# A change to a kernel

A Trainium2 kernel in Tile for eight cores. Each change is traced through the code before it is run; then its result is given, and at the end why.

## The inputs

From the reference program:

~~~python
kernel_name = 'mk_adaln_d1_jaxref_r4_824275'
~~~

The reference program's inputs, by name, type and shape, before any split over the cores:

~~~text
L0_attn_x: bfloat16 [8, 512, 256]
L0_attn_W_attn: bfloat16 [256, 768]
L0_attn_b_attn: bfloat16 [768]
L0_attn_W_proj: bfloat16 [256, 256]
L0_attn_b_proj: bfloat16 [256]
L0_attn_bias_table: bfloat16 [32, 16]
L0_ffn_Wg: bfloat16 [8, 256]
L0_ffn_W1: bfloat16 [8, 512, 256]
L0_ffn_b1: bfloat16 [8, 512]
L0_ffn_A1: bfloat16 [8, 16, 256]
L0_ffn_B1: bfloat16 [8, 512, 16]
L0_ffn_W2: bfloat16 [8, 256, 512]
L0_ffn_b2: bfloat16 [8, 256]
L0_ffn_A2: bfloat16 [8, 16, 512]
L0_ffn_B2: bfloat16 [8, 256, 16]
L0_ffn_W3: bfloat16 [8, 512, 256]
L0_ffn_b3: bfloat16 [8, 512]
L0_ffn_A3: bfloat16 [8, 16, 256]
L0_ffn_B3: bfloat16 [8, 512, 16]
L0_c: bfloat16 [8, 256]
L0_wmod: bfloat16 [256, 1536]
~~~

## The kernel

This version passes the check below. Lines that stand in the diff are not repeated here, as marked.

~~~python
import math
import numpy as np
import concourse.bass as bass
from concourse import mybir
from concourse.kernels.custom_comms.operand import DstId, remote_transfer
from concourse.libnrt import PhysicalAddress, get_dma_mask_from_physical, logical_to_physical_core_id
_AX = ("core_a", "core_b", "hbm")
F32 = mybir.dt.float32
FR = mybir.dt.float32r
BF = mybir.dt.bfloat16
U32 = mybir.dt.uint32
AF = mybir.ActivationFunctionType
ALU = mybir.AluOpType
T = 512
NE = 8
GROUPS = [list(range(8))]
def input_shard_spec():
    s = {"L0_attn_x": (_AX, None, None), "L0_c": (_AX, None)}
    for n in ("W1", "A1", "B1", "W2", "A2", "B2", "W3", "A3", "B3"):
        s["L0_ffn_" + n] = (_AX, None, None)
    return s
def _bucket_diff():
    d = np.arange(384) - 127
    rp = np.maximum(d, 0)
    big = 16 + (np.log(np.maximum(rp, 1).astype(np.float32) / 16) / math.log(8) * 16).astype(np.int32)
    b = np.where(rp < 16, rp, np.minimum(big, 31))
    m = np.zeros((32, 384), np.float32)
    m[b, np.arange(384)] = 1.0
    m[31] -= 1.0
    return m
def kernel(tc, ins, outs):
    nc = tc.nc
    V, S, G, PE, SP = nc.vector, nc.scalar, nc.gpsimd, nc.tensor, nc.sync
# ... lines 34 to 54 stand in the diff
            return PS.tile([128, 512], F32, name="y", tag="y")
        def ps_m():
            return PS.tile([128, 512], F32, name="m", tag="m")
        def ct(shape, dt, name):
            return C.tile(shape, dt, name=name)
        att_pool = tc.sbuf_pool(name="att", bufs=1)
# ... lines 61 to 108 stand in the diff
        b2 = ct([8, 256], BF, "b2")
# ... lines 110 to 131 stand in the diff
            rs = ct([128, 4], F32, name + "rs")
            for tb in range(4):
                V.bn_stats(out=st[:, tb, :], in_=src[:, tb, :])
                V.bn_aggr(out=mv[:, tb, :], in_=st[:, tb, :])
            V.tensor_scalar(rs[:], mv[:, :, 1], 1e-5, None, ALU.add)
# ... lines 137 to 147 stand in the diff
        V.reciprocal(sg[:], sg[:])
        sl = ct([128, 2], F32, "sl")
        V.tensor_tensor(sl[:], sg[:], c_sb[:], ALU.mult)
# ... lines 151 to 192 stand in the diff
        S.activation(bex[:], bps[0:16, 0:384], AF.Exp)
        V.memset(bex[:, 0:127], 0.0)
        SP.dma_start(out=vec_d[:, :], in_=bex[:])
        E = at([128, 16, 256], F32, "E")
        base = vec_d[:, :]
# ... lines 198 to 242 stand in the diff
        lbT = at([16, 1280], BF, "lbT")
        V.tensor_copy(lbT[:], btp[:, 0:1280])
        mine = at([128, 3072], BF, "mine")
        for wi, (w, off) in enumerate(((w1, 0), (w3, 1))):
            for k in range(2):
                p = ps_m()
                for hb in range(4):
                    PE.matmul(p[:, 128 * hb:128 * hb + 128], w[:, hb, 128 * k:128 * k + 128], idb[:],
                              start=(hb == 0), stop=False, skip_group_check=True)
                PE.matmul(p[:], la[:, 256 * wi + 128 * k:256 * wi + 128 * k + 128], lbT[:, 512 * wi:512 * wi + 512],
                          start=False, stop=True, skip_group_check=True)
                o = mine[:, off * 1024 + 512 * k: off * 1024 + 512 * k + 512]
                (V.tensor_copy if k else S.copy)(o, p[:])
        for hh in range(2):
            p = ps_m()
            for h2 in range(2):
                hb = 2 * hh + h2
                for db in range(2):
                    PE.matmul(p[:, 256 * h2 + 128 * db:256 * h2 + 128 * db + 128], w2[:, db, 128 * hb:128 * hb + 128],
                              idb[:], start=(h2 == 0 and db == 0), stop=False, skip_group_check=True)
                PE.matmul(p[:, 256 * h2:256 * h2 + 256], la[:, 512 + 128 * hb:512 + 128 * hb + 128],
                          lbT[:, 1024:1280], start=False, stop=(h2 == 1), skip_group_check=True)
            (V.tensor_copy if hh else S.copy)(mine[:, 2048 + 512 * hh:2048 + 512 * hh + 512], p[:])
        every = ct([128, 8, 3072], BF, "every")
        with tc.collective(replica_groups=GROUPS, shared_outs=[every[:]], sems=1) as cc:
# ... lines 268 to 273 stand in the diff
        V.tensor_copy(b13c[:], b13p[:, 0:64])
        wgp = PS.tile([128, 1024], BF, name="mb", tag="m")
        for k in range(2):
# ... lines 277 to 375 stand in the diff
        def mt(shape, dt, name):
            return M.tile(shape, dt, name=name)
        mv2, rs2 = layernorm_stats(x1, "l2")
        xn2 = mt([128, 4, 256], F32, "xn2")
        for tb in range(4):
            V.tensor_scalar(xn2[:, tb, :], x1[:, tb, :], mv2[:, tb, 0:1], rs2[:, tb:tb + 1], ALU.subtract, ALU.mult)
# ... lines 382 to 388 stand in the diff
            V.tensor_scalar(h2f[:, k, :], h2p[:, k, :], cb(k), sb_(k), ALU.mult, ALU.add)
            S.activation(h2b[:, k, :], h2p[:, k, :], AF.Identity, scale=cb(k), bias=sb_(k))
        lgp = ps_m()
        for tb in range(4):
            for k in range(2):
                PE.matmul(lgp[:, 8 * tb:8 * tb + 8], h2f[:, k, 128 * tb:128 * tb + 128], wgT[:, k, :],
                          start=(k == 0), stop=(k == 1))
        lg = mt([128, 4, 8], F32, "lg")
        V.tensor_copy(lg[:], lgp[:, 0:32].rearrange("p (a e) -> p a e", a=4))
        m8 = mt([128, 4, 8], F32, "m8")
        i8 = ct([128, 4, 8], U32, "i8")
        for tb in range(4):
            V.max(m8[:, tb, :], lg[:, tb, :])
            V.max_index(i8[:, tb, :], m8[:, tb, :], lg[:, tb, :])
        wgt = ct([128, 4, 2], F32, "wgt")
        V.tensor_tensor(wgt[:, :, 1], m8[:, :, 1], m8[:, :, 0], ALU.subtract)
        S.activation(wgt[:, :, 1], wgt[:, :, 1], AF.Exp)
        V.tensor_scalar(wgt[:, :, 0], wgt[:, :, 1], 1.0, None, ALU.add)
        V.reciprocal(wgt[:, :, 0], wgt[:, :, 0])
        V.tensor_tensor(wgt[:, :, 1], wgt[:, :, 1], wgt[:, :, 0], ALU.mult)
        idx = ct([128, 4, 2], F32, "idx")
        V.tensor_copy(idx[:], i8[:, :, 0:2])
# ... lines 411 to 422 stand in the diff
        for a in range(2):
            p = ps_y()
            for t2 in range(2):
                PE.matmul(p[:, 256 * t2:256 * t2 + 256], gT[:, 128 * (2 * a + t2):128 * (2 * a + t2) + 128], b2[:],
                          start=True, stop=True)
            V.tensor_copy(acc[:, 2 * a:2 * a + 2, :].rearrange("p a d -> p (a d)"), p[:])
        oall = M.tile([128, 8, 1024], BF, name="oall")
        G.memset(oall[:], 0.0)
        for e in range(NE):
            gT_e = M.tile([128, 4, T], BF, name="ge", tag="ge", bufs=2)
            for hb in range(4):
                hp = ps_s()
                for w in range(2):
                    for k in range(2):
                        o = 1024 * w + 512 * k + 128 * hb
                        PE.matmul(hp[:, w, :], every[:, e, o:o + 128], h2b[:, k, :], start=(k == 0), stop=(k == 1))
                a1 = M.tile([128, T], BF, name="a1", tag="a1", bufs=3)
                S.activation(a1[:], hp[:, 0, :], AF.Silu, bias=b13c[:, 4 * e + hb:4 * e + hb + 1])
                V.scalar_tensor_tensor(gT_e[:, hb, :], hp[:, 1, :], b13c[:, 32 + 4 * e + hb:33 + 4 * e + hb], a1[:],
                                       ALU.add, ALU.mult)
            for a in range(2):
                p = (ps_y if a else ps_m)()
                for t2 in range(2):
                    tb = 2 * a + t2
                    for hb in range(4):
                        PE.matmul(p[:, 256 * t2:256 * t2 + 256], gT_e[:, hb, 128 * tb:128 * tb + 128],
                                  every[:, e, 2048 + 256 * hb:2048 + 256 * hb + 256], start=(hb == 0), stop=(hb == 3))
                for t2 in range(2):
                    tb = 2 * a + t2
                    V.scalar_tensor_tensor(acc[:, tb, :], p[:, 256 * t2:256 * t2 + 256], gate[:, tb, e:e + 1],
                                           acc[:, tb, :], ALU.mult, ALU.add)
        o_sb = mt([128, 4, 256], BF, "o_sb")
        ob = o_sb[:].rearrange("p a d -> p (a d)")
        V.tensor_tensor(acc[:], acc[:], gb.unsqueeze(1).broadcast_to((128, 4, 256)), ALU.mult)
        V.tensor_tensor(o_sb[:], acc[:], x1[:], ALU.add)
        NCH = 2
        CW = 1024 // NCH
        with tc.collective(replica_groups=GROUPS, shared_outs=[oall[:]], sems=NCH) as cc:
            for arm in tc.SwitchCoreId([mybir.EngineType.Pool], n=128):
                first = arm.logical - arm.logical % 8
                rank = arm.logical % 8
                src_p = int(arm) % 128
                dst_p = logical_to_physical_core_id(first, arm.node_id_4, trn_type="TRN2")
                pa = PhysicalAddress.from_phys(dst_p)
                mask = get_dma_mask_from_physical(src_p, dst_p)
                for ch in range(NCH):
                    cc.remote_dma_fused([remote_transfer(
                        dst_ids=[DstId(rid=pa.rid, pnc=pa.pnc)], dma_engine_mask=mask, remote_sem=cc.sems[ch].sem,
                        src=ob[:, CW * ch:CW * ch + CW], dst=oall[:, rank, CW * ch:CW * ch + CW])])
                if rank == 0:
                    for ch in range(NCH):
                        tot = sum(bin(get_dma_mask_from_physical(
                            logical_to_physical_core_id(first + r, arm.node_id_4, trn_type="TRN2"), dst_p)).count("1")
                            for r in range(8))
                        cc.wait_inc(cc.sems[ch], tot, acquire=[oall[:, :, CW * ch:CW * ch + CW]])
        for ch in range(NCH):
            for r in range(8):
                (SP if r % 2 else S).dma_start(
# ... lines 481 to 483 stand in the diff
~~~

## The check

Each version is built for the chip and then run in the instruction-level simulator with its race detector on. The run must end, and the outputs must be finite and agree with the reference within bounds. A version can fail by a data race, a semaphore race, a deadlock, NaN or inf, wrong values, a read of memory that it has not written, or a refusal by the build. The simulator fills memory that was never written with NaN and refuses most reads of bytes that still belong to an earlier tile. Tile gives a tile its slot at its first write; tiles of one tag take their slots in the order in which the code first writes them, while other ready work may be reordered; a deadlock over slots is found when the kernel is built.

## Change 1, to the kernel above

~~~diff
--- before.py
+++ after.py
@@ -34,21 +34,21 @@
     I = {k.replace("L0_", ""): v for k, v in ins.items()}
     import ml_dtypes
     oh_d = nc.inline_tensor(_bucket_diff().astype(ml_dtypes.bfloat16), name="c_bucket")
-    idt_np = np.eye(128, dtype=np.float32)
-    id_d = nc.inline_tensor(idt_np, name="c_ident")
-    idb_d = nc.inline_tensor(idt_np.astype(ml_dtypes.bfloat16), name="c_identb")
-    msk_np = np.zeros((128, 8), np.float32)
+    cst_np = np.zeros((128, 144), np.float32)
+    cst_np[:, 0:128] = np.eye(128)
     for p in range(128):
-        msk_np[p, (p // 16) % 2] = 0.25
-        msk_np[p, 4 + p // 32] = 1.0 if p % 32 == 16 else 0.0
-    msk_d = nc.inline_tensor(msk_np, name="c_mask")
-    io_d = nc.inline_tensor(np.tile(np.arange(8, dtype=np.float32), (128, 1)), name="c_iota")
+        cst_np[p, 128 + (p // 16) % 2] = 0.25
+        cst_np[p, 132 + p // 32] = 1.0 if p % 32 == 16 else 0.0
+    cst_np[:, 136:144] = np.arange(8)
+    cst_d = nc.inline_tensor(cst_np, name="c_const")
     vec_d = nc.dram_tensor("vecbias", [16, 384], F32)
+    ET = mybir.EngineType
     with (
         tc.sbuf_pool(name="cst", bufs=1) as C,
         tc.sbuf_pool(name="wrk", bufs=2) as W,
-        tc.psum_pool(name="ps", bufs=2) as PS,
     ):
+        ps_pool = tc.psum_pool(name="ps", bufs=2)
+        PS = ps_pool.__enter__()
         def ps_s():
             return PS.tile([128, 2, 512], F32, name="s", tag="s")
         def ps_y():
@@ -61,48 +61,58 @@
         A = att_pool.__enter__()
         def at(shape, dt, name):
             return A.tile(shape, dt, name=name)
+        S.preload_act_table_set("natural_log_exp_and_others")
+        c_sb = ct([128, 2], BF, "c_sb")
+        S.dma_start(out=c_sb[:], in_=I["c"][0].rearrange("(k p) -> p k", p=128))
         x_sb = ct([128, 4, 256], BF, "x_sb")
         SP.dma_start(out=x_sb[:], in_=I["attn_x"][0].rearrange("(tb p) d -> p tb d", p=128))
-        c_sb = ct([128, 2], BF, "c_sb")
-        S.dma_start(out=c_sb[:], in_=I["c"][0].rearrange("(k p) -> p k", p=128), )
-        idf = ct([128, 128], F32, "idf")
-        SP.dma_start(out=idf[:], in_=id_d[:, :])
-        idb = ct([128, 128], BF, "idb")
-        S.dma_start(out=idb[:], in_=idb_d[:, :])
-        wm = at([128, 2, 1536], BF, "wm")
-        SP.dma_start(out=wm[:], in_=I["wmod"][:, :].rearrange("(k p) o -> p k o", p=128))
         wa = at([128, 2, 768], BF, "wa")
         S.dma_start(out=wa[:], in_=I["attn_W_attn"][:, :].rearrange("(k p) o -> p k o", p=128))
-        msk = ct([128, 8], F32, "msk")
-        SP.dma_start(out=msk[:], in_=msk_d[:, :])
-        ba6 = ct([6, 128], BF, "ba6")
-        S.dma_start(out=ba6[:], in_=I["attn_b_attn"][:].rearrange("(o p) -> o p", p=128))
         tbl = ct([32, 16], BF, "tbl")
         SP.dma_start(out=tbl[:], in_=I["attn_bias_table"][:, :])
         oh = at([32, 384], BF, "oh")
         SP.dma_start(out=oh[:], in_=oh_d[:, :])
-        rows = ct([1, 512], BF, "rows")
-        SP.dma_start(out=rows[0:1, 0:256], in_=I["attn_b_attn"][512:768].unsqueeze(0))
-        SP.dma_start(out=rows[0:1, 256:512], in_=I["attn_b_proj"][:].unsqueeze(0))
+        wmv = I["wmod"][:, :].rearrange("(k p) o -> p k o", p=128)
+        wm = at([128, 2, 1536], BF, "wm")
+        SP.dma_start(out=wm[:, :, 0:512], in_=wmv[:, :, 0:512])
+        cst = ct([128, 144], F32, "cst")
+        SP.dma_start(out=cst[:], in_=cst_d[:, :])
+        idf, msk, io8 = cst[:, 0:128], cst[:, 128:136], cst[:, 136:144]
+        ba6 = ct([6, 128], BF, "ba6")
+        SP.dma_start(out=ba6[:], in_=I["attn_b_attn"][:].rearrange("(o p) -> o p", p=128))
+        rows = ct([1, 256], BF, "rows")
+        SP.dma_start(out=rows[:], in_=I["attn_b_attn"][512:768].unsqueeze(0))
+        w1 = A.tile([128, 4, 256], BF, name="w1", tag="w1")
+        SP.dma_start(out=w1[:], in_=I["ffn_W1"][0].rearrange("(hb p) d -> p hb d", p=128))
+        w3 = A.tile([128, 4, 256], BF, name="w3", tag="w3")
+        SP.dma_start(out=w3[:], in_=I["ffn_W3"][0].rearrange("(hb p) d -> p hb d", p=128))
+        w2 = at([128, 2, 512], BF, "w2")
+        SP.dma_start(out=w2[:], in_=I["ffn_W2"][0].rearrange("(db p) h -> p db h", p=128))
+        la = at([16, 1024], BF, "la")
+        SP.dma_start(out=la[:, 0:256], in_=I["ffn_A1"][0])
+        SP.dma_start(out=la[:, 256:512], in_=I["ffn_A3"][0])
+        SP.dma_start(out=la[:, 512:1024], in_=I["ffn_A2"][0])
+        lb = at([128, 10, 16], BF, "lb")
+        SP.dma_start(out=lb[:, 0:4, :], in_=I["ffn_B1"][0].rearrange("(hb p) r -> p hb r", p=128))
+        SP.dma_start(out=lb[:, 4:8, :], in_=I["ffn_B3"][0].rearrange("(hb p) r -> p hb r", p=128))
+        SP.dma_start(out=lb[:, 8:10, :], in_=I["ffn_B2"][0].rearrange("(db p) r -> p db r", p=128))
+        SP.dma_start(out=wm[:, :, 512:1536], in_=wmv[:, :, 512:1536])
+        vp = at([128, 4, 16, 128], FR, "vp")
+        vp6 = vp[:].rearrange("q i (b j p) c -> q i b j p c", b=2, j=4, p=2)
+        G.memset(vp[:].bitcast(F32), 0.0)
+        for j in range(4):
+            for b in range(2):
+                G.memset(vp6[:, :, b, j, :, 32 * j + 16:32 * j + 17].bitcast(F32), 1.0)
+        ones_r = ct([1, 128], FR, "ones_r")
+        G.memset(ones_r[:].bitcast(F32), 1.0)
         wp = at([128, 4, 256], BF, "wp")
         G.memset(wp[:], 0.0)
+        wpv = I["attn_W_proj"][:, :].rearrange("(b j p d) o -> j b d p o", b=2, j=4, p=2)
         for j in range(4):
-            SP.dma_start(out=wp[32 * j:32 * j + 16, :, :],
-                         in_=I["attn_W_proj"][:, :].rearrange("(g j d) o -> j d g o", j=4, d=16)[j])
-        w1 = at([128, 4, 256], BF, "w1")
-        S.dma_start(out=w1[:], in_=I["ffn_W1"][0].rearrange("(hb p) d -> p hb d", p=128))
-        w3 = at([128, 4, 256], BF, "w3")
-        S.dma_start(out=w3[:], in_=I["ffn_W3"][0].rearrange("(hb p) d -> p hb d", p=128))
-        w2 = at([128, 2, 512], BF, "w2")
-        S.dma_start(out=w2[:], in_=I["ffn_W2"][0].rearrange("(db p) h -> p db h", p=128))
-        la = at([16, 1024], BF, "la")
-        S.dma_start(out=la[:, 0:256], in_=I["ffn_A1"][0])
-        S.dma_start(out=la[:, 256:512], in_=I["ffn_A3"][0])
-        S.dma_start(out=la[:, 512:1024], in_=I["ffn_A2"][0])
-        lb = at([128, 10, 16], BF, "lb")
-        S.dma_start(out=lb[:, 0:4, :], in_=I["ffn_B1"][0].rearrange("(hb p) r -> p hb r", p=128))
-        S.dma_start(out=lb[:, 4:8, :], in_=I["ffn_B3"][0].rearrange("(hb p) r -> p hb r", p=128))
-        S.dma_start(out=lb[:, 8:10, :], in_=I["ffn_B2"][0].rearrange("(db p) r -> p db r", p=128))
+            for b in range(2):
+                SP.dma_start(out=wp[32 * j:32 * j + 16, 2 * b:2 * b + 2, :], in_=wpv[j, b])
+        bpb = at([128, 256], BF, "bpb")
+        SP.dma_start(out=bpb[:], in_=I["attn_b_proj"][:].unsqueeze(0).broadcast_to((128, 256)))
         b13 = at([64, 128], BF, "b13")
         SP.dma_start(out=b13[0:32, :], in_=I["ffn_b1"][:, :].rearrange("e (hb p) -> (e hb) p", p=128))
         SP.dma_start(out=b13[32:64, :], in_=I["ffn_b3"][:, :].rearrange("e (hb p) -> (e hb) p", p=128))
@@ -110,22 +120,6 @@
         SP.dma_start(out=b2[:], in_=I["ffn_b2"][:, :])
         wg = ct([8, 256], BF, "wg")
         SP.dma_start(out=wg[:], in_=I["ffn_Wg"][:, :])
-        io8 = ct([128, 8], F32, "io8")
-        SP.dma_start(out=io8[:], in_=io_d[:, :])
-        idr = ct([128, 128], FR, "idr")
-        V.tensor_copy(idr[:], idf[:])
-        selL = ct([128, 4], FR, "selL")
-        V.tensor_copy(selL[:], msk[:, 4:8])
-        vp = at([128, 4, 16, 128], FR, "vp")
-        G.memset(vp[:].bitcast(F32), 0.0)
-        for j in range(4):
-            G.memset(vp[:, :, j::4, 32 * j + 16:32 * j + 17].bitcast(F32), 1.0)
-        ones_r = ct([1, 128], FR, "ones_r")
-        G.memset(ones_r[:].bitcast(F32), 1.0)
-        wa_r = at([128, 2, 768], FR, "wa_r")
-        G.tensor_copy(wa_r[:], wa[:])
-        bv_r = ct([1, 256], FR, "bv_r")
-        V.tensor_copy(bv_r[:], rows[0:1, 0:256])
         def layernorm_stats(src, name):
             st = ct([128, 4, 6], F32, name + "st")
             mv = ct([128, 4, 2], F32, name + "mv")
@@ -137,11 +131,6 @@
             S.activation(rs[:], rs[:], AF.Ln)
             S.activation(rs[:], rs[:], AF.Exp, scale=-0.5)
             return mv, rs
-        mv1, rs1 = layernorm_stats(x_sb, "l1")
-        xn = A.tile([128, 4, 256], FR, name="xn", tag="xn")
-        for tb in range(4):
-            V.tensor_scalar(xn[:, tb, :], x_sb[:, tb, :], mv1[:, tb, 0:1], rs1[:, tb:tb + 1],
-                            ALU.subtract, ALU.mult)
         sg = ct([128, 2], F32, "sg")
         S.activation(sg[:], c_sb[:], AF.Exp, scale=-1.0)
         V.tensor_scalar(sg[:], sg[:], 1.0, None, ALU.add)
@@ -151,42 +140,6 @@
         shl = ct([128, 2, 2], BF, "shl")
         V.tensor_copy(shl[:, :, 0], sl[:])
         V.tensor_tensor(shl[:, :, 1], sl[:], shl[:, :, 0], ALU.subtract)
-        shb = at([128, 2, 2, 128], BF, "shb")
-        V.tensor_copy(shb[:], shl[:].unsqueeze(3).broadcast_to((128, 2, 2, 128)))
-        mps = ps_m()
-        cols = [0, 1, 3, 4]
-        for a, blk in enumerate(cols):
-            for m in range(2):
-                o = 2 * (2 * a + m)
-                for k in range(2):
-                    PE.matmul(mps[:, o:o + 2], wm[:, k, blk * 256 + m * 128: blk * 256 + m * 128 + 128],
-                              shl[:, k, :], start=(k == 0), stop=(k == 1))
-        mcol = ct([128, 8], F32, "mcol")
-        mcs = ct([128, 16], F32, "mcs")
-        V.tensor_copy(mcs[:], mps[:, 0:16])
-        mc2 = mcs[:].rearrange("p (a t) -> p a t", t=2)
-        V.tensor_tensor(mcol[:], mc2[:, :, 0], mc2[:, :, 1], ALU.add)
-        V.tensor_scalar(mcol[:, 2:4], mcol[:, 2:4], 1.0, None, ALU.add)
-        V.tensor_scalar(mcol[:, 6:8], mcol[:, 6:8], 1.0, None, ALU.add)
-        sa = lambda k: mcol[:, k:k + 1]
-        ca = lambda k: mcol[:, 2 + k:3 + k]
-        sb_ = lambda k: mcol[:, 4 + k:5 + k]
-        cb = lambda k: mcol[:, 6 + k:7 + k]
-        gps = ps_m()
-        for a, blk in enumerate((2, 5)):
-            n = 0
-            for k in range(2):
-                for hl in range(2):
-                    PE.matmul(gps[:, a * 256:a * 256 + 256], shb[:, k, hl, :],
-                              wm[:, k, blk * 256:blk * 256 + 256], start=(n == 0), stop=(n == 3))
-                    n += 1
-        gab = ct([128, 512], F32, "gab")
-        gsg = ct([128, 512], F32, "gsg")
-        V.tensor_scalar(gab[:], gps[:], -0.25, None, ALU.min)
-        V.scalar_tensor_tensor(gsg[:], gps[:], 0.25, gab[:], ALU.max, ALU.subtract)
-        V.scalar_tensor_tensor(gsg[:], gps[:], 0.0, gsg[:], ALU.is_ge, ALU.mult)
-        V.tensor_tensor(gab[:], gab[:], gsg[:], ALU.add)
-        ga, gb = gab[:, 0:256], gab[:, 256:512]
         bps = ps_m()
         PE.matmul(bps[0:16, 0:384], tbl[:], oh[:], start=True, stop=True)
         bex = ct([16, 384], F32, "bex")
@@ -198,45 +151,78 @@
         for q in range(4):
             src = bass.AP(tensor=base.tensor, offset=384 * 4 * q, ap=[[1, 128], [384, 4], [1, 256]])
             SP.dma_start(out=E[:, 4 * q:4 * q + 4, :], in_=src)
+        mv1, rs1 = layernorm_stats(x_sb, "l1")
+        idr = ct([128, 128], FR, "idr")
+        V.tensor_copy(idr[:], idf)
+        idb = ct([128, 128], BF, "idb")
+        V.tensor_copy(idb[:], idf)
+        xn = A.tile([128, 4, 256], FR, name="xn", tag="xn")
+        for tb in range(4):
+            V.tensor_scalar(xn[:, tb, :], x_sb[:, tb, :], mv1[:, tb, 0:1], rs1[:, tb:tb + 1],
+                            ALU.subtract, ALU.mult)
+        wa_r = at([128, 2, 768], FR, "wa_r")
+        S.copy(wa_r[:], wa[:])
+        mps = ps_m()
+        mcs = ct([128, 16], F32, "mcs")
+        mcol = ct([128, 8], F32, "mcol")
+        def mod_cols(a0, blks):
+            for a, blk in enumerate(blks):
+                for m in range(2):
+                    o = 2 * (2 * (a0 + a) + m)
+                    for k in range(2):
+                        PE.matmul(mps[:, o:o + 2], wm[:, k, blk * 256 + m * 128: blk * 256 + m * 128 + 128],
+                                  shl[:, k, :], start=(k == 0), stop=(k == 1))
+            V.tensor_copy(mcs[:, 4 * a0:4 * a0 + 8], mps[:, 4 * a0:4 * a0 + 8])
+            mc2 = mcs[:].rearrange("p (a t) -> p a t", t=2)[:, 2 * a0:2 * a0 + 4, :]
+            V.tensor_tensor(mcol[:, 2 * a0:2 * a0 + 4], mc2[:, :, 0], mc2[:, :, 1], ALU.add)
+            V.tensor_scalar(mcol[:, 2 * a0 + 2:2 * a0 + 4], mcol[:, 2 * a0 + 2:2 * a0 + 4], 1.0, None, ALU.add)
+        mod_cols(0, (0, 1))
+        sa = lambda k: mcol[:, k:k + 1]
+        ca = lambda k: mcol[:, 2 + k:3 + k]
+        sb_ = lambda k: mcol[:, 4 + k:5 + k]
+        cb = lambda k: mcol[:, 6 + k:7 + k]
         hps = ps_s()
         for tb in range(4):
             for k in range(2):
                 PE.matmul(hps[:, k, 128 * tb:128 * tb + 128], xn[:, tb, 128 * k:128 * k + 128], idr[:],
                           start=True, stop=True)
         hT = A.tile([128, 2, T], FR, name="hT", tag="hT")
-        V.tensor_scalar(hT[:, 0, :], hps[:, 0, :], ca(0), sa(0), ALU.mult, ALU.add)
-        S.activation(hT[:, 1, :], hps[:, 1, :], AF.Identity, scale=ca(1), bias=sa(1))
         hTr = at([128, 2, T], FR, "hTr")
+        rev = lambda ap: ap.rearrange("p (i c) -> p i c", i=4)[:, :, ::-1]
         for k in range(2):
-            G.tensor_copy(hTr[:, k, :].rearrange("p (i c) -> p i c", i=4),
-                          hT[:, k, :].bitcast(F32).rearrange("p (i c) -> p i c", i=4)[:, :, ::-1])
+            V.tensor_scalar(hT[:, k, :], hps[:, k, :], ca(k), sa(k), ALU.mult, ALU.add)
+            S.activation(hTr[:, k, :].rearrange("p (i c) -> p i c", i=4), rev(hps[:, k, :]), AF.Identity,
+                         scale=ca(k), bias=sa(k))
         bqp = PS.tile([128, 1024], BF, name="mb", tag="m")
         PE.transpose(bqp[:, 0:6], ba6[:], idb[0:6, 0:6])
         bqk = ct([128, 6], F32, "bqk")
         V.tensor_copy(bqk[:], bqp[:, 0:6])
-        qm = [[None, None], [None, None]]
-        kT = [None, None]
-        for b in range(2):
+        bv_r = ct([1, 256], FR, "bv_r")
+        V.tensor_copy(bv_r[:], rows[:])
+        qm = [[at([128, T], FR, f"qm{p}{b}") for b in range(2)] for p in range(2)]
+        kT = [at([128, T], FR, f"kT{b}") for b in range(2)]
+        def qk_proj(b):
             pq = ps_y()
             for k in range(2):
                 PE.matmul(pq[:], wa_r[:, k, 256 + 128 * b:256 + 128 * b + 128], hTr[:, k, :], start=(k == 0), stop=(k == 1))
-            kT[b] = at([128, T], FR, f"kT{b}")
             S.activation(kT[b][:], pq[:], AF.Identity, bias=bqk[:, 2 + b:3 + b])
             pq = ps_y()
             for k in range(2):
                 PE.matmul(pq[:], wa_r[:, k, 128 * b:128 * b + 128], hT[:, k, :], start=(k == 0), stop=(k == 1))
             for p in range(2):
-                qm[p][b] = at([128, T], FR, f"qm{p}{b}")
                 V.tensor_scalar(qm[p][b][:], pq[:], bqk[:, b:b + 1], msk[:, p:p + 1], ALU.add, ALU.mult)
+        qk_proj(0)
         pv = ps_s()
         for tb in range(4):
             o = pv[:, tb // 2, (tb % 2) * 256:(tb % 2) * 256 + 256]
             for k in range(2):
                 PE.matmul(o, hTr[:, k, 128 * tb:128 * tb + 128], wa_r[:, k, 512:768], start=(k == 0), stop=False)
             PE.matmul(o, ones_r[:], bv_r[:], start=False, stop=True)
-        pv5 = pv[:].rearrange("p a (c g j d) -> p (a c) g j d", c=2, j=4, d=16)
-        for j in range(4):
-            (V.tensor_copy if j % 2 else S.copy)(vp[:, :, j::4, 32 * j:32 * j + 16], pv5[:, :, :, j, :])
+        pv6 = pv[:].rearrange("q a (c b j p d) -> q (a c) b j p d", c=2, b=2, j=4, p=2, d=16)
+        for b in range(2):
+            for j in range(4):
+                (V.tensor_copy if j % 2 else S.copy)(vp6[:, :, b, j, :, 32 * j:32 * j + 16], pv6[:, :, b, j, :, :])
+        qk_proj(1)
         btp = PS.tile([16, 2048], BF, name="sb", tag="s")
         for i in range(10):
             PE.transpose(btp[:, 128 * i:128 * i + 128], lb[:, i, :], idb[:])
@@ -268,6 +254,19 @@
             (recv,) = cc.sems
             inc = cc.remote_dma_broadcast_einops(every[:], mine[:], remote_sem=recv, repeat="R p f -> S p R f")
             cc.wait_inc(recv, inc, acquire=[every[:]])
+        mod_cols(2, (3, 4))
+        shb = at([128, 2, 2, 128], BF, "shb")
+        G.tensor_copy(shb[:], shl[:].unsqueeze(3).broadcast_to((128, 2, 2, 128)))
+        gps = ps_m()
+        for a, blk in enumerate((2, 5)):
+            n = 0
+            for k in range(2):
+                for hl in range(2):
+                    PE.matmul(gps[:, a * 256:a * 256 + 256], shb[:, k, hl, :],
+                              wm[:, k, blk * 256:blk * 256 + 256], start=(n == 0), stop=(n == 3))
+                    n += 1
+        gab = ct([128, 512], F32, "gab")
+        S.copy(gab[:], gps[:])
         b13p = PS.tile([128, 1024], BF, name="mb", tag="m")
         PE.transpose(b13p[:, 0:64], b13[:], idb[0:64, 0:64])
         b13c = ct([128, 64], F32, "b13c")
@@ -277,99 +276,138 @@
             PE.transpose(wgp[:, 8 * k:8 * k + 8], wg[:, 128 * k:128 * k + 128], idb[0:8, 0:8])
         wgT = ct([128, 2, 8], F32, "wgT")
         V.tensor_copy(wgT[:], wgp[:, 0:16].rearrange("p (k e) -> p k e", k=2))
-        wp_r = ct([128, 4, 256], FR, "wp_r")
-        G.tensor_tensor(wp_r[:], wp[:], ga.unsqueeze(1).broadcast_to((128, 4, 256)), ALU.mult)
-        bp_r = ct([1, 256], FR, "bp_r")
-        V.tensor_tensor(bp_r[:], rows[0:1, 256:512], gab[0:1, 0:256], ALU.mult)
+        ps_pool.__exit__(None, None, None)
+        ap_pool = tc.psum_pool(name="psa", bufs=1)
+        PA = ap_pool.__enter__()
         yn2 = [A.tile([128, 2, T], FR, name=f"yn{a}", tag=t) for a, t in enumerate(("xn", "hT"))]
         yn = [yn2[Q // 2][:, Q % 2, :] for Q in range(4)]
-        units = []
-        for Q in range(4):
-            hd = [4 * Q + j for j in range(4)]
-            for a in (0, 1):
-                units.append((Q, 0, [(0, gi, h, 0, 512) for gi, h in enumerate((hd[a], hd[a + 2]))], a))
-            units.append((Q, 2, [(2, i // 2, hd[i], 256 * (i % 2), 256) for i in (0, 2, 1, 3)], 0))
-            for a in (0, 1):
-                hs = (hd[a], hd[a + 2])
-                units.append((Q, 1, [(3, gi, h, 384, 128) for gi, h in enumerate(hs)] +
-                              [(1, gi, h, 0, 384) for gi, h in enumerate(hs)], a))
-        NU = len(units)
+        wp_r = ct([128, 4, 256], FR, "wp_r")
+        x1b = ct([128, 4, 256], F32, "x1b")
+        ga, gb = gab[:, 0:256], gab[:, 256:512]
+        def gate_signs():
+            gsg = A.tile([128, 512], F32, name="gsg", tag="w1")
+            gmn = A.tile([128, 512], F32, name="gmn", tag="w3")
+            G.tensor_scalar(gmn[:], gab[:], -0.25, None, ALU.min)
+            G.tensor_scalar(gsg[:], gab[:], 0.25, None, ALU.max)
+            G.tensor_tensor(gsg[:], gsg[:], gmn[:], ALU.subtract)
+            G.tensor_scalar(gab[:], gab[:], 0.0, None, ALU.is_ge)
+            G.tensor_tensor(gsg[:], gsg[:], gab[:], ALU.mult)
+            G.tensor_tensor(gab[:], gmn[:], gsg[:], ALU.add)
+        def gate_fold():
+            G.tensor_tensor(wp_r[:], wp[:], ga.unsqueeze(1).broadcast_to((128, 4, 256)), ALU.mult)
+        def gate_resid():
+            t = at([128, 256], F32, "bpg")
+            G.tensor_tensor(t[:], bpb[:], ga, ALU.mult)
+            G.tensor_tensor(x1b[:], x_sb[:], t[:].unsqueeze(1).broadcast_to((128, 4, 256)), ALU.add)
+        pairs = []
+        for b in range(2):
+            for p in range(2):
+                for i in (0, 1):
+                    pairs.append((b, p, i))
+                if p == 0:
+                    pairs.append((b, None, 2))
+        NP = len(pairs)
         yps, pts, later = {}, {}, {}
         def defer(n, fn):
             later.setdefault(n, []).append(fn)
         def qk_exp_mult(n):
-            Q, kind, un, a = units[n]
-            sp = ps_s()
-            for (i, gi, h, o, w) in un:
-                g, p = (h % 8) // 2, h % 2
-                PE.matmul(sp[:, gi, o:o + w], kT[Q // 2][32 * g:32 * g + 32, 128 * i:128 * i + 128],
-                          qm[p][Q // 2][32 * g:32 * g + 32, 128 * i:512], start=True, stop=True)
-            pt = W.tile([128, 2, 512], FR, name="pt", tag="pt", bufs=4)
-            pts[n] = pt
-            ptf = pt[:].bitcast(F32)
-            S.activation(pt[:], sp[:], AF.Exp)
-            if kind == 2:
-                Eq = E[:, 4 * Q:4 * Q + 4, :].rearrange("p (a h) c -> p a (h c)", a=2)
-                G.tensor_tensor(pt[:, 1, :], ptf[:, 1, :], Eq[:, 1, :], ALU.mult)
-                V.tensor_tensor(pt[:, 0, :], ptf[:, 0, :], Eq[:, 0, :], ALU.mult)
-                return
-            Eh = E[:, 4 * Q + a:4 * Q + a + 3:2, :]
-            if kind == 1:
-                G.tensor_tensor(pt[:, :, 384:512], ptf[:, :, 384:512], Eh[:, :, 0:128], ALU.mult)
-            V.tensor_tensor(pt[:, :, 0:256], ptf[:, :, 0:256], Eh, ALU.mult)
-        def pv_unit(n):
-            Q, kind, un, a = units[n]
-            if Q not in yps:
-                yps[Q] = ps_y()
-            pt = pts.pop(n)
-            un = sorted(un, key=lambda x: (x[0] == 3, x[2] % 4 >= 2))
-            for q, (i, gi, h, o, w) in enumerate(un):
-                PE.matmul(yps[Q][:, 128 * i:512], vp[:, i, h, :], pt[:, gi, o:o + w],
-                          start=(n % 5 == 0 and q == 0), stop=(n % 5 == 4 and q == len(un) - 1), skip_group_check=True)
-        def post(Q, n):
+            b, p, kind = pairs[n]
+            sps = [PA.tile([128, 2, 512], F32, name="s", tag="s", bufs=3) for _ in range(2)]
+            def qk(g, par, i, o, w):
+                PE.matmul(sps[g // 2][:, g % 2, o:o + w], kT[b][32 * g:32 * g + 32, 128 * i:128 * i + 128],
+                          qm[par][b][32 * g:32 * g + 32, 128 * i:512], start=True, stop=True)
+            for (i, o, w) in {0: [(0, 0, 512)], 1: [(3, 384, 128), (1, 0, 384)], 2: [(2, 0, 256), (2, 256, 256)]}[kind]:
+                for g in range(4):
+                    qk(g, o // 256 if kind == 2 else p, i, o, w)
+            for u in range(2):
+                pt = W.tile([128, 2, 512], FR, name="pt", tag="pt", bufs=4)
+                pts[n, u] = pt
+                ptf = pt[:].bitcast(F32)
+                S.activation(pt[:], sps[u][:], AF.Exp)
+                h0 = 8 * b + 4 * u
+                if kind == 2:
+                    Eq = E[:, h0:h0 + 4, :].rearrange("p (a h) c -> p a (h c)", a=2)
+                    G.tensor_tensor(pt[:, 1, :], ptf[:, 1, :], Eq[:, 1, :], ALU.mult)
+                    V.tensor_tensor(pt[:, 0, :], ptf[:, 0, :], Eq[:, 0, :], ALU.mult)
+                    continue
+                Eh = E[:, h0 + p:h0 + p + 3:2, :]
+                if kind == 1:
+                    G.tensor_tensor(pt[:, :, 384:512], ptf[:, :, 384:512], Eh[:, :, 0:128], ALU.mult)
+                V.tensor_tensor(pt[:, :, 0:256], ptf[:, :, 0:256], Eh, ALU.mult)
+        def pv_unit(n, u):
+            b, p, kind = pairs[n]
+            pt = pts.pop((n, u))
+            for par in ((0, 1) if p is None else (p,)):
+                if (b, par) not in yps:
+                    yps[b, par] = PA.tile([128, 512], F32, name="y", tag="y", bufs=2)
+            if kind == 0:
+                todo = [(p, 0, 0, 512)]
+            elif kind == 1:
+                todo = [(p, 1, 0, 384), (p, 3, 384, 128)]
+            else:
+                todo = [(0, 2, 0, 256), (1, 2, 256, 256)]
+            for (par, i, o, w) in todo:
+                for gi in range(2):
+                    g = 2 * u + gi
+                    first, last = seen.setdefault((b, par), [0, 16])
+                    seen[b, par][0] += 1
+                    PE.matmul(yps[b, par][:, 128 * i:512], vp[:, i, 8 * b + 2 * g + par, :], pt[:, gi, o:o + w],
+                              start=(first == 0), stop=(first == 15), skip_group_check=True)
+        seen = {}
+        def post(b, p):
             st = {}
+            Q = 2 * b + p
+            y = yps[b, p]
             def f0():
                 st["ysb"] = W.tile([128, T], FR, name="ysb", tag="ysb")
-                V.tensor_copy(st["ysb"][:], yps[Q][:])
+                V.tensor_copy(st["ysb"][:], y[:])
             def f1():
-                st["lps"] = ps_m()
                 for tb in range(4):
-                    PE.matmul(st["lps"][:, 4 * tb:4 * tb + 4], st["ysb"][:, 128 * tb:128 * tb + 128], selL[:],
+                    PE.matmul(y[:, 4 * tb:4 * tb + 4], st["ysb"][:, 128 * tb:128 * tb + 128], selL[:],
                               start=True, stop=True)
                 rl = W.tile([128, 16], F32, name="rl", tag="rl")
-                V.reciprocal(rl[:], st["lps"][:, 0:16])
+                V.reciprocal(rl[:], y[:, 0:16])
                 st["rb"] = W.tile([128, 16, 32], FR, name="rb", tag="rb")
                 V.tensor_copy(st["rb"][:], rl[:].unsqueeze(2).broadcast_to((128, 16, 32)))
             def f2():
-                st["rps"] = ps_m()
                 for tb in range(4):
-                    PE.matmul(st["rps"][:, 128 * tb:128 * tb + 128],
+                    PE.matmul(y[:, 128 * tb:128 * tb + 128],
                               st["rb"][:, 4 * tb:4 * tb + 4, :].rearrange("p a b -> p (a b)"), idr[:],
                               start=True, stop=True)
-                V.tensor_tensor(yn[Q], st["ysb"][:].bitcast(F32), st["rps"][:], ALU.mult)
-            for d, f in ((0, f0), (1, f1), (2, f2)):
-                defer(n + d, f)
-        ET = mybir.EngineType
+                V.tensor_tensor(yn[Q], st["ysb"][:].bitcast(F32), y[:], ALU.mult)
+            return f0, f1, f2
+        selL = ct([128, 4], FR, "selL")
+        V.tensor_copy(selL[:], msk[:, 4:8])
+        def finished(n, now):
+            b, p, kind = pairs[n]
+            if kind == 1 and p == 1 or kind == 2:
+                f0, f1, f2 = post(b, 1 if kind == 1 else 0)
+                f0()
+                defer(now + 1, f1)
+                defer(now + 2, f2)
         with tc.manual_schedule(engines={ET.PE, ET.Activation, ET.DVE, ET.Pool}):
-            for n in range(NU + 6):
-                if n < NU:
+            for n in range(NP + 4):
+                if n < NP:
                     qk_exp_mult(n)
-                if 0 <= n - 3 < NU:
-                    pv_unit(n - 3)
-                    if (n - 3) % 5 == 4:
-                        post((n - 3) // 5, n)
                 for f in later.pop(n, []):
                     f()
-            for n in sorted(later):
-                for f in later[n]:
-                    f()
-        x1 = ct([128, 4, 256], F32, "x1")
+                if 0 <= n - 2 < NP:
+                    pv_unit(n - 2, 1)
+                    finished(n - 2, n)
+                if 0 <= n - 1 < NP:
+                    pv_unit(n - 1, 0)
+                for k, f in ((0, gate_signs), (3, gate_fold), (5, gate_resid)):
+                    if n == k:
+                        f()
+        ap_pool.__exit__(None, None, None)
+        ps_pool = tc.psum_pool(name="psm", bufs=2)
+        PS = ps_pool.__enter__()
+        x1 = x1b
         for tb in range(4):
             p = ps_m()
             for Q in range(4):
-                PE.matmul(p[:, 0:256], yn[Q][:, 128 * tb:128 * tb + 128], wp_r[:, Q, :], start=(Q == 0), stop=False)
-            PE.matmul(p[:, 0:256], ones_r[:], bp_r[:], start=False, stop=True)
-            V.tensor_tensor(x1[:, tb, :], p[:, 0:256], x_sb[:, tb, :], ALU.add)
+                PE.matmul(p[:, 0:256], yn[Q][:, 128 * tb:128 * tb + 128], wp_r[:, Q, :], start=(Q == 0), stop=(Q == 3))
+            V.tensor_tensor(x1[:, tb, :], p[:, 0:256], x1b[:, tb, :], ALU.add)
         att_pool.__exit__(None, None, None)
         moe_pool = tc.sbuf_pool(name="moe", bufs=1)
         M = moe_pool.__enter__()
@@ -382,7 +420,7 @@
         h2p = ps_s()
         for tb in range(4):
             for k in range(2):
-                PE.transpose(h2p[:, k, 128 * tb:128 * tb + 128], xn2[:, tb, 128 * k:128 * k + 128], idf[:])
+                PE.transpose(h2p[:, k, 128 * tb:128 * tb + 128], xn2[:, tb, 128 * k:128 * k + 128], idf)
         h2f = mt([128, 2, T], F32, "h2f")
         h2b = mt([128, 2, T], BF, "h2b")
         for k in range(2):
@@ -411,12 +449,12 @@
         gate = mt([128, 4, 8], F32, "gate")
         g2 = mt([128, 4, 8], F32, "g2")
         for tb in range(4):
-            V.tensor_scalar(gate[:, tb, :], io8[:], idx[:, tb, 0:1], wgt[:, tb, 0:1], ALU.is_equal, ALU.mult)
-            V.tensor_scalar(g2[:, tb, :], io8[:], idx[:, tb, 1:2], wgt[:, tb, 1:2], ALU.is_equal, ALU.mult)
+            V.tensor_scalar(gate[:, tb, :], io8, idx[:, tb, 0:1], wgt[:, tb, 0:1], ALU.is_equal, ALU.mult)
+            V.tensor_scalar(g2[:, tb, :], io8, idx[:, tb, 1:2], wgt[:, tb, 1:2], ALU.is_equal, ALU.mult)
         V.tensor_tensor(gate[:], gate[:], g2[:], ALU.add)
         gtp = ps_m()
         for tb in range(4):
-            PE.transpose(gtp[0:8, 128 * tb:128 * tb + 128], gate[:, tb, :], idf[:])
+            PE.transpose(gtp[0:8, 128 * tb:128 * tb + 128], gate[:, tb, :], idf)
         gT = mt([8, T], BF, "gT")
         V.tensor_copy(gT[:], gtp[0:8, :])
         acc = mt([128, 4, 256], F32, "acc")
@@ -481,3 +519,4 @@
                     out=outs[0][r].rearrange("(tb p) d -> p tb d", p=128)[:, 2 * ch:2 * ch + 2, :],
                     in_=oall[:, r, CW * ch:CW * ch + CW].rearrange("p (tb d) -> p tb d", d=256))
         moe_pool.__exit__(None, None, None)
+        ps_pool.__exit__(None, None, None)
~~~

### Trace

1. Hunks in order.
- Constants: one `cst_d` [128,144] replaces identity, mask and iota. `ps_pool` is entered by hand.
- Loads: `wm` comes in two parts, `vp` and `wp` get a (b j p) head order, `rows` shrinks to [1,256], `bpb` is new, `w1`/`w3` get explicit tags.
- Front: gate and modulation blocks move. `mod_cols` is called twice on one `mps` tile. `hTr` comes from PSUM on ScalarE.
- After the collective: `mod_cols(2, ...)`, `shb` on Pool, `gps`, and `gab` as a raw copy.
- Attention: PSUM pool `psa` (tag `s` 3 slots, `y` 2 slots), `pairs`, a new pv order, `post` reusing `y`, gate work on Pool, then pool `psm`.
- Tail: `x1 = x1b`, `idf` and `io8` as views, final pool exit.

2. Constants. Is each column where its reader looks? `idf, msk, io8 = cst[:, 0:128], cst[:, 128:136], cst[:, 136:144]`. The mask parity goes to 128 + (p//16)%2, which is `msk[:, 0:2]`. The selector goes to 132 + p//32, which is `msk[:, 4:8]`. The iota fills 136..143. `idb` and `idr` are now written by `V.tensor_copy` from `idf` before the first transpose (`bqp`) and the first `idr` matmul (`hps`). These agree.

3. `wm` halves. `mod_cols(0, (0, 1))` reads columns 0..511, which is the first DMA. Blocks 3, 4, 2, 5 read 512..1535, which is the second. In `mod_cols`, a0=0 gives o=0,2,4,6; a0=2 gives o=8,10,12,14. The copies take `mps[:, 0:8]` and `mps[:, 8:16]`, both written. `mc2` is cut at pairs 0:4 or 4:8, and `mcol` gets 0:4 or 4:8 with one added at 2:4 and 6:8. `sa`, `ca`, `sb_`, `cb` match. A later start clears bits of the bank, not data, as the Trainium skill's PSUM page states, so finished columns survive.

4. Does the long-lived `mps` starve tag `m` (2 slots)? `bps` and `mps` take both. `bps` is freed by the Exp into `bex`, so `bqp` and then the six fold tiles can pass one at a time through that slot. `mod_cols(2)` needs no new slot, only `wm` and `shl`, and this region is outside `manual_schedule`, so it may also go ahead. No cycle.

5. Head layout. Is it consistent from V to projection? Head = 8b+2j+p. `pv6` splits 512 as c=2, b=2, j=4, p=2, d=16, whose product is 512, with (a c) the token block. It lands in `vp6[:, :, b, j, :, 32j:32j+16]`; the ones column is 32j+16. `pv_unit` reads head `8 * b + 2 * g + par`. `wp[32j:32j+16, 2b:2b+2, :]` takes `wpv[j, b]`, shape [16,2,256]. `yn` is indexed by Q=2b+p, as is `wp_r`. Row 32j+16 meets a zero row of `wp`. Everything lines up.

6. `hTr`. ScalarE and VectorE both read bank k of `hps`; Tile orders two engines on one bank of a tensor. The reversal is on c, as before, and scale and bias are SBUF columns of `mcol`. `wa_r` is written as float32r by `S.copy`. Legal.

7. PSUM sizes in `psa`: three `s` slots at 2 banks make 6, two `y` slots make 2, total 8 banks. `ps` and `psm`: 2×2+2+2 = 8. Each predecessor pool is exited first.

8. Row tiles in `qk`. Four K=32 matmuls start at partitions 0, 32, 64, 96, so they may run concurrently, and the skill warns about different row tiles in one bank. The output is `sps[g // 2][:, g % 2, o:o + w]`: g=0,1,2,3 go to four different banks, for every kind. In kind 2 the second sweep (o=256, parity 1) keeps the same g per bank. Kind 1 fills 384..511 and 0..383; kind 2 fills both halves; kind 0 fills 0..511. No unwritten column reaches Exp.

9. Bias windows. h0=8b+4u; `E[:, h0 + p:h0 + p + 3:2, :]` gives heads h0+p and h0+p+2, equal to g=2u and 2u+1. The last case (b=1, u=1, p=1) ends at 16. Kind 2 uses (gi, parity), matching `pv_unit`'s o=0/256.

10. Accumulation counts. Parity 0 of b: kind 0 gives 4, kind 1 gives 8, kind 2 gives 4: 16. Parity 1: 4 (kind 2), 4, 8: 16. `first == 15` is the last. Does parity 1 suffer because its first matmul is i=2, columns 256..511? Its start clears the bank's bits. Later `pv_unit(3, 0)` writes 0..511 without start: columns 0..255 have clear bits and are overwritten, 256..511 accumulate. That is the rule of the PSUM page.

11. `pt` slots, 4. At n=2 the tile (2,1) is a fifth one, while `pv_unit(0, 1)` stands later in the code. On PE the order is qk(2), then pv(0,1); qk(2) needs `s` slots released by Exp(0,1) and Exp(1,0), which precede on ScalarE. pv(0,1) needs only the multiply of (0,1). So Exp(2,1) merely stalls until PE passes.
At n=5 PE does qk(5), f1's matmuls, pv(3,1). f1 needs f0, which stands in DVE's n=4 after multiply(4,1), which needs pv(2,1) on PE at n=4. No cycle.

12. `y` slots. yps[0,0]: f0 at n=4, f1 at 5, f2 at 6. yps[1,0] is first written by pv(5,0) at n=6, emitted after f2. That write waits for DVE's f2 multiply, behind multiply(6,1), which needs pv(4,1), earlier on PE than pv(5,0). It is open. yps[1,1] at n=8 follows f2 of (0,1) at n=8 the same way. The end: finished(9) at n=11, f1 at 12, f2 at 13, and `range(NP + 4)` reaches 13.

13. `post` overwrites y. f1 writes columns 0..15 after f0's copy has read the whole bank; `V.reciprocal` reads just those 16. f2 writes all 512 after it. Tile's tracking orders these, and each DVE operation has one PSUM input.

14. Gate on Pool. All operands are SBUF, since `S.copy(gab[:], gps[:])` evacuates PSUM. gmn=min, gsg=max−gmn, times (gab≥0), plus gmn: the old formula. `gsg`/`gmn` are 2 KiB, as `w1`/`w3` are, whose readers are the fold matmuls, already ahead. `gate_fold` at n=3 and `gate_resid` at n=5 follow on Pool. `x1b` = x + bias·ga, and the projection adds onto it in place, replacing the removed ones-row matmul. `gb` still views final `gab`.

15. Unseen points: how `preload_act_table_set` behaves and whether PSUM and SBUF pools may close interleaved; the Trainium skill does not say.

16. Weighing. No race, unwritten read or slot cycle was found. The riskiest access is the `pt` tile (2,1) written ahead of its slot's last reader in code order; the PE sequence qk(2) then pv(0,1), which waits on nothing later, closes it. The forecast is a pass, with remaining doubt on build-time slot and pool handling.

Verdict before the run: it passes the check (chance of passing: 79 in 100).

### Result

The version passed the check.

## Why change 1 passed

A near version deadlocked:

~~~text
concourse.bass_interp.DeadlockException: Deadlock detected!
Tile y_569 (needed by I-570, InstMatmult from kernel.py::354) is waiting for a slot of tag 'y' (without tag= or offset=, a tile's tag is its name) of pool 'psa' (bufs=2); all of that tag's slots are held by y_443, y_486.
If the tiles on a line above must be live at the same time, raise bufs= for their tag or give some of them another tag.
Core 0, ins I-571, InstMatmult from kernel.py::354 deadlocked waiting for instruction I-570, InstMatmult from kernel.py::354 to start in instruction I-571
[cut]
~~~

From that version to this one:

~~~diff
--- before.py
+++ after.py
@@ -382,23 +382,22 @@
             b, p, kind = pairs[n]
             if kind == 1 and p == 1 or kind == 2:
-                for d, f in enumerate(post(b, 1 if kind == 1 else 0)):
-                    defer(now + d, f)
+                f0, f1, f2 = post(b, 1 if kind == 1 else 0)
+                f0()
+                defer(now + 1, f1)
+                defer(now + 2, f2)
         with tc.manual_schedule(engines={ET.PE, ET.Activation, ET.DVE, ET.Pool}):
-            for n in range(NP + 2):
+            for n in range(NP + 4):
                 if n < NP:
                     qk_exp_mult(n)
-                if 0 <= n - 2:
+                for f in later.pop(n, []):
+                    f()
+                if 0 <= n - 2 < NP:
                     pv_unit(n - 2, 1)
                     finished(n - 2, n)
                 if 0 <= n - 1 < NP:
                     pv_unit(n - 1, 0)
-                for f in later.pop(n, []):
-                    f()
                 for k, f in ((0, gate_signs), (3, gate_fold), (5, gate_resid)):
                     if n == k:
                         f()
-            for n in sorted(later):
-                for f in later[n]:
-                    f()
         ap_pool.__exit__(None, None, None)
         ps_pool = tc.psum_pool(name="psm", bufs=2)
~~~

Tag `y` in `psa` has two slots, and four tiles pass through it. `yps[0,0]` is first written by `pv_unit(0, 0)` at n=1 and `yps[0,1]` by `pv_unit(2, 0)` at n=3, so both slots are full when `pv_unit(5, 0)` needs one for `yps[1,0]` at n=6. The slot comes free only after f2 of (0,0), due at n=6, has made its last read of `y`. That f2 also has PE matmuls.

In this version `for f in later.pop(n, [])` stands before the `pv_unit` calls. PE therefore issues f2's matmuls first, DVE's `V.tensor_tensor(yn[Q], ...)` ends the tile's life, and the new matmul then gets the slot. The fourth tile, `yps[1,1]`, written by `pv_unit(7, 0)` at n=8, follows f2 of (0,1), also due at n=8.

The near version popped `later` after both `pv_unit` calls. Inside `manual_schedule` PE keeps code order, so the matmul waiting for a slot stood ahead of the f2 matmuls needed to free it. The message fits: `y_569` waits for tag `y` (bufs=2), held by `y_443` and `y_486`. By the order of first writes these are `yps[1,0]`, `yps[0,0]` and `yps[0,1]`, and counting the tiles and instructions that the near version's loop creates from `y_443` on puts the next two `y` tiles at exactly 486 and 569.

The deciding rule, two slots and a fixed PE order, comes from the code and the message. Chip behaviour was not run.

The trace in hindsight. The forecast was right. Step 12 decided it: it placed f0, f1 and f2 of (0,0) at n=4, 5 and 6, put the first write of `yps[1,0]` after f2, and followed DVE's wait back to `pv(4,1)`, earlier on PE. The recounts hold: 16 matmuls per accumulator in step 10, 8 banks in step 7, and a last f2 at n=13 in step 12. Step 16 named the `pt` slot as the riskiest access, while the near version broke on the `y` slot, which step 12 had already closed. Step 15 left open the table preload and the closing order of the pools; the pass settles that the build and the simulator accept both.

To carry over. When work that frees a PSUM slot is deferred inside a manually scheduled loop, check that its instructions on an engine come before that engine's first write to the tile of the tag that needs that slot.
